# A change to a kernel

A Trainium2 kernel in raw Bass. Each change is traced through the code before it is run; then its result is given, and at the end why.

## The inputs

The reference program's inputs, by name, type and shape:

~~~text
x: float32 [8, 256, 256]
ctx_1024: float32 [8, 256, 256]
fside_Bx1xSxS2_0: float32 [8, 1, 256, 256]
L0_attn_in_proj_w: float32 [256, 1288]
L0_attn_conv_weight: float32 [768, 1, 4]
L0_attn_conv_bias: float32 [768]
L0_attn_dt_bias: float32 [8]
L0_attn_A_log: float32 [8]
L0_attn_D_param: float32 [8]
L0_attn_norm_weight: float32 [512]
L0_attn_out_proj_w: float32 [512, 256]
L0_xattn_Wq: float32 [1024, 256]
L0_xattn_Wk: float32 [1024, 256]
L0_xattn_Wv: float32 [1024, 256]
L0_xattn_Wo: float32 [256, 1024]
L0_ffn_g1: float32 [256]
L0_ffn_g2: float32 [256]
L0_ffn_wq: float32 [256, 256]
L0_ffn_wk: float32 [256, 64]
L0_ffn_wv: float32 [256, 64]
L0_ffn_wo: float32 [256, 256]
L0_ffn_gate: float32 [256, 4]
L0_ffn_w1: float32 [4, 256, 768]
L0_ffn_w2: float32 [4, 768, 256]
L0_ffn_w3: float32 [4, 256, 768]
~~~

## The kernel

This version passes the check below. Parts that the changes do not touch are left out, as marked.

~~~python
from contextlib import ExitStack
import numpy as np
import concourse.bass as bass
from concourse import mybir
F32 = mybir.dt.float32
I32 = mybir.dt.int32
FR = mybir.dt.float32r
ALU = mybir.AluOpType
ACT = mybir.ActivationFunctionType
AX_X = mybir.AxisListType.X
P = 128
B, S, D = 8, 256, 256
KD = D // P
TOK = B * S
GT = 4
NG = TOK // (P * GT)
GN = GT * P
QT = S // P
DI, NST, NH, HD, TAPS = 512, 128, 8, 64, 4
XT = DI // P
CT = XT + 2
PROJ = 2 * DI + 2 * NST + NH
# ... lines 23 to 32 left out
NE, HID = 4, 3 * D
# ... lines 34 to 36 left out
C_ID, C_UPTO, C_AFTER, C_CAUSAL, C_ROW, C_LOW = 0, 128, 256, 384, 640, 644
# ... lines 38 to 62 left out
def semaphores(nc, ctx, stage, names):
    return {n: ctx.enter_context(nc.semaphore(f"{stage}_{n}")) for n in names.split()}
# ... lines 65 to 67 left out
def split_matmul(pe, out, a, b, start, stop):
    (ah, al), (bh, bl) = a, b
    pe.matmul(out, ah, bl, start=start, stop=False)
    pe.matmul(out, al, bh, start=False, stop=False)
    return pe.matmul(out, ah, bh, start=False, stop=stop)
# ... lines 73 to 126 left out
def keep_busy(pe, bank, K, n):
    for _ in range(n):
        pe.matmul(bank[:].rearrange("p (a b) -> p a b", b=P), K["identr"][:],
                  K["identr"][:].unsqueeze(1).to_broadcast([P, GN // P, P]), start=True, stop=True)
# ... lines 131 to 144 left out
def load_weights(nc, ctx, I, W, RAWS, K, XN, ps, stored):
# ... lines 146 to 151 left out
    with ExitStack() as own:
# ... lines 153 to 159 left out
        def _(sp):
            sp.dma_start(XN[:], I["x"][0]).then_inc(s["x_in"], 16)
            sp.dma_start(raw[:, :, CONV], I["win"][:, :, CONV]).then_inc(s["win_conv_in"], 16)
            sp.dma_start(raw[:, :, GATE], I["win"][:, :, GATE]).then_inc(s["win_gate_in"], 16)
# ... lines 164 to 167 left out
            sp.sem_inc(stored, 32)
# ... lines 169 to 173 left out
        def _(act):
# ... lines 175 to 185 left out
            for k in range(KD):
                act.wait_ge(s["x_turned"], k + 1)
                part_high(act, K["uh"][:, k, :], ps[k][:]).then_inc(s["x_high"], 1)
        @block.vector
        def _(dve):
# ... lines 191 to 197 left out
            for k in range(KD):
                dve.wait_ge(s["x_high"], k + 1)
                part_low(dve, K["ul"][:, k, :], ps[k][:], K["uh"][:, k, :]).then_inc(s["x_low"], 1)
# ... lines 201 to 204 left out
            dve.tensor_scalar(K["nw"][:], K["nw"][:], float(DI) ** 0.5, None, ALU.mult).then_inc(s["constants_ready"], 1)
            ch.sync()
    return s
def project_values(pe, bank, n, context, W):
    t, half = n // 2, n % 2
    for k in range(KD):
        ins = split_matmul(pe, bank[:], [x[:, k, t * P:(t + 1) * P] for x in context],
                           [w[:, k, half * 512:(half + 1) * 512] for w in W["wv"]], k == 0, k == KD - 1)
    return ins
def gate_logits(pe, bank, K, W, ready):
    (hh, hl), gate = K["h"], W["gate"]
    for t in range(GT):
        for k in range(KD):
# ... lines 218 to 223 stand in the diff
            return own.enter_context(nc.sbuf_tensor(f"a_{name}{g}", shape, dt))
        xs = sb("xs", [P, CT, GN])
        context_high, context_low = K["context"]
        yh, yl = sb("yh", [P, GT, XT, P], FR), sb("yl", [P, GT, XT, P], FR)
        y = sb("y", [P, 2, DI])
        st, nt = sb("st", [P, GT, 6]), sb("nt", [P, 3, GT])
        uh, ul = K["uh"], K["ul"]
        cv, th = sb("cv", [P, 3, GN]), sb("th", [P, 2, GN])
        zg = sb("zg", [P, GT, DI])
        dtf = th[0:NH, 1, :]
        v, r, e, den, zz, z2, acc, dt, a = (sb(n, [P, GT, NH]) for n in "v r e den zz z2 acc dt a".split())
        av = sb("av", [P, 2, NH, P])
        lm = sb("lm", [P, 2, NH, P])
        gm = sb("gm", [P, 2, P])
        g01 = sb("g01", [P, P])
        dec = sb("dec", [P, GT, NH])
        xd = sb("xd", [P, 2, DI])
# ... lines 241 to 253 stand in the diff
        @block.sync
        def _(sp):
            sp.dma_start(CX[0][:], I["ctxT"][g]).then_inc(s["next_ctx"], 16)
            sp.dma_start(CX[1][:], I["mask"][g]).then_inc(s["next_mask"], 16)
            sp.wait_ge(s["x_times_dt"], 1)
            clear(sp, last)
            sp.wait_ge(s["next_ctx"], 16)
            sp.wait_ge(s["next_mask"], 16)
        @block.gpsimd
        def _(pool):
            ch = Chain(pool, s["rates_chain"])
            if g == 0:
                for k in range(XT):
# ... lines 267 to 272 left out
            ch.link(pool.tensor_tensor(zz[:], e[:], den[:], ALU.mult))
            ch.link(pool.tensor_tensor(z2[:], zz[:], zz[:], ALU.mult))
            ch.link(pool.tensor_scalar(acc[:], z2[:], 1.0 / 15, None, ALU.mult))
            for m in (13, 11, 9, 7, 5, 3):
                ch.link(pool.tensor_scalar(acc[:], acc[:], 1.0 / m, None, ALU.add))
                ch.link(pool.tensor_tensor(acc[:], acc[:], z2[:], ALU.mult))
            ch.link(pool.tensor_scalar(acc[:], acc[:], 1.0, 2.0, ALU.add, ALU.mult))
# ... lines 280 to 325 stand in the diff
                    pe.wait_ge(s["x_times_dt"], t - 1)
                for k in range(XT):
                    ins = pe.transpose(T[t % 2][:, k * P:(k + 1) * P], xs[:, k, t * P:(t + 1) * P], ident)
                ins.then_inc(s["x_turned"], 1)
                if t == 0:
                    pe.wait_ge(s["decay_rates"], 1)
                else:
                    pe.wait_ge(s["small_bank_read"], t)
                pe.matmul(SM[:, 0:P], xs[:, XT, t * P:(t + 1) * P], xs[:, XT + 1, t * P:(t + 1) * P], start=True, stop=True)
                if c:
                    pe.matmul(SM[:, P:2 * P], xs[:, XT, (t - 1) * P:t * P], xs[:, XT + 1, t * P:(t + 1) * P],
                              start=True, stop=True)
                ins = pe.matmul(SM[:, 2 * P:2 * P + NH], upto if c else after, a[:, t, :], start=True, stop=True)
                ins.then_inc(s["chunk_scores"], 1)
                pe.wait_ge(s["decays_masked"], t + 1)
                for i, bank in enumerate(DB):
                    if t:
                        pe.wait_ge(s["decays_exp"], 2 * t - 1 + i)
                    elif i == 0:
                        pe.wait_ge(s["z_gated"], GT)
                    ins = pe.matmul(bank[:], after, av[:, t % 2, i * HH:(i + 1) * HH, :], start=True, stop=True)
                    ins.then_inc(s["decay_sums_half"], 1)
                pe.wait_ge(s["decay_sums_half"], 2 * t + 2)
                pe.sem_inc(s["decay_sums"], 1)
            def mid(t):
# ... lines 351 to 354 left out
                for k in range(XT):
                    pe.matmul(J[t % 2][:, k * P:(k + 1) * P], xs[:, k, t * P:(t + 1) * P], K["dd"][:, k, :], start=k == 0, stop=False)
                pe.wait_ge(s["scores_decayed"], t + 1)
                for h in range(NH):
                    ins = pe.matmul(J[t % 2][:, h * HD:(h + 1) * HD], lm[:, t % 2, h, :], xd[:, t % 2, h * HD:(h + 1) * HD],
                                    start=False, stop=h == NH - 1)
                ins.then_inc(s["y_product"], 1)
                if t % QT:
# ... lines 363 to 365 left out
                    pe.matmul(YO[:], g01[:], xdd[:], start=True, stop=True).then_inc(s["state_product"], 1)
            def turn(t):
                pe.wait_ge(s["y_gated"], t + 1)
                pe.wait_ge(s["x_times_dt"], min(t + 3, GT))
                if t >= 2:
                    pe.wait_ge(s["y_low"], t - 1)
                for k in range(XT):
                    ins = pe.transpose(T[t % 2][:, k * P:(k + 1) * P], y[:, t % 2, k * P:(k + 1) * P], ident)
                ins.then_inc(s["y_turned"], 1)
            def project(t):
# ... lines 376 to 378 left out
                for k in range(XT):
                    ins = split_matmul(pe, OUT[t][:, 0:D], (yh[:, t, k, :], yl[:, t, k, :]),
                                       [w[:, k, :] for w in W["wout"]], k == 0, k == XT - 1)
# ... lines 382 to 389 left out
            if g == 0:
                pe.wait_ge(w["mamba_low"], 1)
            project(0)
            turn(GT - 1)
            for t in range(1, GT):
                project(t)
            pe.wait_ge(s["context_low"], 1)
# ... lines 397 to 408 stand in the diff
                if t >= 2:
                    act.wait_ge(s["decay_sums"], t - 1)
                for h in range(NH):
                    ins = act.activation(av[:, t % 2, h, :], upto, ACT.Copy, scale=a[:, t, h:h + 1])
                ins.then_inc(s["decays_masked"], 1)
# ... lines 414 to 427 stand in the diff
                    act.activation(e[:], e[:], ACT.Exp).then_inc(s["exp_dt"], 1)
                if n >= 1:
                    act.wait_ge(s["conv_done"], n)
# ... lines 431 to 440 stand in the diff
            def squares(t):
                act.wait_ge(s["y_gated"], t + 1)
                if t:
                    act.wait_ge(s["y_squares"], t)
                act.activation(sq, y[:, t % 2, :], ACT.Square, accum_out=ss[:, t:t + 1]).then_inc(s["y_squares"], 1)
            def split_high(i):
                n, k = SPLIT[i]
                act.wait_ge(*((w["wout_scaled"], 1) if n == "wout" else (w[f"{n}_in"], 16)))
                act.activation(piece_of(W[n][0], n, k, SIZE[n]), piece_of(RAWS[n], n, k, SIZE[n]),
                               ACT.Copy).then_inc(w["mamba_high"], 1)
            for t in range(GT):
                if t >= 2:
                    act.wait_ge(s["y_product"], t - 1)
                for j, bank in enumerate(DB):
                    act.wait_ge(s["decay_sums_half"], 2 * t + j + 1)
                    act.activation(lm[:, t % 2, j * HH:(j + 1) * HH, :], bank[:], ACT.Exp).then_inc(s["decays_exp"], 1)
                act.wait_ge(s["small_bank_read"], t + 1)
                act.activation(dec[:, t, :], dec[:, t, :], ACT.Exp).then_inc(s["chunk_decays_exp"], 1)
                if t + 2 < GT:
                    masks(t + 2)
# ... lines 461 to 467 left out
            act.wait_ge(s["next_ctx"], 16)
            act.wait_ge(s["y_product"], GT)
            act.activation(context_high[:], CX[0][:].rearrange("p k n -> p (k n)"), ACT.Copy).then_inc(s["context_high"], 1)
# ... lines 471 to 473 left out
        def _(dve):
# ... lines 475 to 489 left out
            def split_low(i):
                n, k = SPLIT[i]
                dve.wait_ge(w["mamba_high"], i + 1)
                dve.tensor_tensor(piece_of(W[n][1], n, k, SIZE[n]), piece_of(RAWS[n], n, k, SIZE[n]),
                                  piece_of(W[n][0], n, k, SIZE[n]).bitcast(F32), ALU.subtract).then_inc(w["mamba_low"], 1)
            convolve(0)
            dve.wait_ge(s["dt_turned"], 1)
# ... lines 497 to 511 left out
            def front(t):
# ... lines 513 to 519 left out
                dve.tensor_copy(dec[:, t, :], SM[:, 2 * P:2 * P + NH]).then_inc(s["small_bank_read"], 1)
                if t >= 2:
                    dve.wait_ge(s["y_product"], t - 1)
                dve.tensor_tensor(heads(xd[:, t % 2, :]), heads(T[t % 2][:]), wide(dt[:, t, :]), ALU.mult).then_inc(s["x_times_dt"], 1)
            def decays(t):
# ... lines 525 to 527 left out
                if t % QT:
                    dve.wait_ge(s["chunk_decays_exp"], t)
                    dve.wait_ge(s["x_times_dt"], t)
# ... lines 531 to 534 left out
            def mid(t):
                dve.wait_ge(s["z_gated"], t + 1)
# ... lines 537 to 540 left out
                if t % QT:
                    dve.wait_ge(s["state_product"], t // QT + 1)
                    dve.wait_ge(s["chunk_decays_exp"], t + 1)
                    dve.tensor_tensor(heads(yo), heads(YO[:]), wide(dec[:, t, :]), ALU.mult).then_inc(s["state_part"], 1)
# ... lines 545 to 547 left out
                else:
                    dve.tensor_tensor(y[:, t % 2, :], zg[:, t, :], J[t % 2][:], ALU.mult).then_inc(s["y_gated"], 1)
# ... lines 550 to 553 left out
            for i in range(GT + 1):
                if i < GT:
                    if i == 0:
# ... lines 557 to 561 left out
                        dve.wait_ge(last["stored"], 32)
                        dve.wait_ge(s["decay_rates"], 1)
# ... lines 564 to 575 left out
            for t in range(GT):
                dve.wait_ge(s["out_projected"], t + 1)
                dve.scalar_tensor_tensor(out=XG[:, t, :], in0=OUT[t][:, 0:D], scalar=rs[:, t:t + 1],
                                         in1=XN[:, t, :], op0=ALU.mult, op1=ALU.add).then_inc(s["residual_added"], 1)
                dve.wait_ge(s["residual_added"], t + 1)
# ... lines 581 to 587 left out
def stage_cross(nc, ctx, g, W, RAWS, K, XN, XG, CX, KL, ps, s, w, last):
    with ExitStack() as own:
        def sb(name, shape, dt=F32):
            return own.enter_context(nc.sbuf_tensor(f"b_{name}{g}", shape, dt))
# ... lines 592 to 595 left out
        uh, ul = K["uh"], K["ul"]
# ... lines 597 to 613 left out
        TB = (PJ, PJ, PJ, PJ, T2[0], T2[1], PJ, T2[0])
        RB = (*S3, O2[0])
# ... lines 616 to 638 left out
        def _(sp):
            clear(sp, last)
            for j in range(ET):
                sp.wait_ge(s["k_high"], j + 1)
                if j >= 2:
                    sp.wait_ge(s["scores_ready"], 4 * (j - 1))
# ... lines 645 to 658 left out
        def _(pool):
            pool.memset(va[:, :, :, XD], 1.0).then_inc(s["ones_set"], 1)
            for i, (n, k) in enumerate(SPLIT):
                pool.wait_ge(w["cross_high"], i + 1)
                pool.tensor_tensor(piece_of(W[n][1], n, k, SIZE[n]), piece_of(RAWS[n], n, k, SIZE[n]),
                                   piece_of(W[n][0], n, k, SIZE[n]).bitcast(F32), ALU.subtract).then_inc(w["cross_low"], 1)
        @block.tensor
        def _(pe):
            def project_v(n):
                bank = (PJ, *S3)[n % 4]
                pe.wait_ge(s["v_placed_by_scalar"], n - 3)
                project_values(pe, bank, n, c, W).then_inc(s["v_projected"], 1)
# ... lines 671 to 681 left out
            def scores(n):
# ... lines 683 to 696 left out
                ins.then_inc(s["scores_ready"], 1)
# ... lines 698 to 720 left out
            def turn_heads(i):
                t, h = i % GT, i // GT
                if TB[i] in TB[:i]:
                    pe.wait_ge(s["heads_low"], i - TB[:i][::-1].index(TB[i]))
# ... lines 725 to 741 left out
            pe.wait_ge(s["ones_set"], 1)
# ... lines 743 to 787 left out
        def _(act):
            def place_v(n):
                t, half, bank = n // 2, n % 2, (PJ, *S3)[n % 4]
# ... lines 791 to 807 left out
            def high(i):
# ... lines 809 to 811 left out
                act.activation(heads(0, i % GT), TB[i][:].rearrange("p (k n) -> p k n", k=4), ACT.Copy).then_inc(s["heads_high"], 1)
            place_v(0)
            act.wait_ge(s["x_turned"], 1)
            for k in range(KD):
                part_high(act, uh[:, k, :], T2[k][:]).then_inc(s["x_high"], 1)
# ... lines 817 to 848 left out
        def _(dve):
            ch = Chain(dve, s["chain"])
            def place_v(n):
                t, half, bank = n // 2, n % 2, (PJ, *S3)[n % 4]
                dve.wait_ge(s["v_projected"], n - 3)
                dve.tensor_copy(va[:, t, half * 8:half * 8 + 8, 0:XD],
                                bank[:].rearrange("p (h d) -> p h d", h=8)).then_inc(s["v_placed_by_vector"], 1)
            def masked(n):
                b = n // 2 % 2
                dve.wait_ge(s["scores_ready"], n + 1)
# ... lines 859 to 897 left out
            for k in range(KD):
                dve.wait_ge(s["x_high"], k + 1)
                part_low(dve, ul[:, k, :], T2[k][:], uh[:, k, :]).then_inc(s["x_low"], 1)
# ... lines 901 to 917 left out
            def add(t):
                dve.wait_ge(s["out_projected"], GT + t + 1)
                dve.tensor_tensor(XG[:, t, :], XG[:, t, :], RB[t][:, 0:D], ALU.add).then_inc(s["residual_added"], 1)
                dve.wait_ge(s["residual_added"], t + 1)
# ... lines 922 to 929 left out
def stage_attention(nc, ctx, g, I, W, K, XN, XG, RAW, rows_of, ps, s, weights_in, last):
    weights, at_rows, at_out = rows_of
    with ExitStack() as own:
        def sb(name, shape, dt=F32):
            return own.enter_context(nc.sbuf_tensor(f"c_{name}{g}", shape, dt))
# ... lines 935 to 937 left out
        xr = sb("xr", [P, GT, D])
# ... lines 939 to 947 left out
        uh, ul = K["uh"], K["ul"]
# ... lines 949 to 967 left out
        BB, SB, TB, OB = ps[0], ps[1:4], ps[4:6], ps[6:8]
        RB = (*SB, OB[0])
# ... lines 970 to 990 left out
        def _(sp):
            sp.dma_start(XN[:], I["x"][(g + 1) % NG]).then_inc(s["next_x_in"], 16)
# ... lines 993 to 1000 left out
            sp.wait_ge(s["residual_added"], GT)
            sp.dma_start(at_out[g], XG[:]).then_inc(s["stored"], 16)
            sp.wait_ge(s["h_normed"], GT)
            sp.dma_start(at_rows[g], xr[:]).then_inc(s["stored"], 16)
        @block.gpsimd
        def _(pool):
            pool.memset(v[:, :, :, AD], 1.0).then_inc(s["ones_set"], 1)
            pool.tensor_copy(repeat[:], identr.bitcast(F32).rearrange("p (a d) -> p a d", d=AD).unsqueeze(2)
                             .to_broadcast([P, 2 * AKV, 2 * REP, AD])).then_inc(s["repeat_set"], 1)
            for t in range(GT):
                pool.wait_ge(s["qk_high"], 2 * t + 2)
                q = rot[:, t % 2, 0:AH * AD].rearrange("p (g d) -> p g d", g=AKV)
                k = rot[:, t % 2, AH * AD:NR * AD].rearrange("p (g d) -> p g d", g=AKV)
                pool.tensor_tensor(ks[:, t, :, 1, :], k, ks[:, t, :, 0, :].bitcast(F32), ALU.subtract).then_inc(s["qk_low"], 1)
                pool.tensor_tensor(qs[:, t, :, 1, :], q, qs[:, t, :, 0, :].bitcast(F32), ALU.subtract).then_inc(s["qk_low"], 1)
            for hf in range(2):
                pool.wait_ge(s["first_q_placed"], hf + 1)
# ... lines 1018 to 1020 left out
            for m in range(1, AKV):
                pool.wait_ge(s["built_placed"], 3 * m - 2)
                if m >= 2:
                    pool.wait_ge(s["scores_ready"], PER * (m - 1))
# ... lines 1025 to 1028 left out
        def _(pe):
# ... lines 1030 to 1038 left out
            def turn_first(hf):
                pe.wait_ge(s["qk_low"], 2 * QT * (hf + 1))
# ... lines 1041 to 1047 left out
                ins.then_inc(s["first_q_built"], 1)
            def repeat_first(hf):
                pe.wait_ge(s["k_copied"], hf + 1)
                if hf:
                    pe.wait_ge(s["first_kv_placed"], hf)
# ... lines 1053 to 1055 left out
                ins.then_inc(s["first_kv_built"], 1)
            def build(i):
                m, what = i // 3 + 1, i % 3
                if i:
                    pe.wait_ge(s["built_placed"], i)
                else:
                    pe.wait_ge(s["first_q_placed"], 2)
                    pe.wait_ge(s["first_masked"], 2 * FIRST)
# ... lines 1064 to 1070 left out
            def scores(n):
                m, b, r = where(n)
                if m == 0:
                    if r < FIRST:
                        pe.wait_ge(s["first_masked"], FIRST * b + r + 1)
                    else:
                        pe.wait_ge(s["q_masked"], (REP - FIRST) * b + r + 1 - FIRST)
                    if r == 0:
                        pe.wait_ge(s["first_kv_placed"], b + 1)
                else:
                    if n % PER == 0:
                        pe.wait_ge(s["built_placed"], 3 * m)
                    if n % PER < REP:
                        pe.wait_ge(s["q_masked"], REP * m + r + 1)
                if n < 3:
                    pe.wait_ge(s["v_copied"], n + 2)
# ... lines 1087 to 1093 left out
                ins.then_inc(s["scores_ready"], 1)
# ... lines 1095 to 1112 left out
            def turn_half(hf, src, bank, done):
                for k in range(KD):
                    for t in range(QT):
                        ins = pe.transpose(bank[:, (k * QT + t) * P:(k * QT + t + 1) * P],
                                           src[:, hf * QT + t, k * P:(k + 1) * P], ident)
                ins.then_inc(done, 1)
            pe.wait_ge(s["ones_set"], 1)
            pe.wait_ge(s["repeat_set"], 1)
# ... lines 1121 to 1123 left out
            pe.wait_ge(s["v_copied"], 1)
# ... lines 1125 to 1129 left out
            for n in range(NHD + 1):
# ... lines 1131 to 1138 left out
                if n in NEXT:
                    k = NEXT.index(n)
                    if k == 0:
                        pe.wait_ge(s["built_placed"], 3 * AKV - 3)
                        pe.wait_ge(s["next_normed"], GT)
                    else:
                        pe.wait_ge(s["next_low"], k)
                    for t in range(GT):
                        ins = pe.transpose(BB[:, t * P:(t + 1) * P], xr[:, t, k * P:(k + 1) * P], ident)
                    ins.then_inc(s["next_turned"], 1)
                if n == NHD - 2:
                    pe.wait_ge(s["heads_normalised"], (NHD - REP) // 2)
                    turn_half(0, ot, BB, s["heads_turned"])
            def project(t):
                pe.wait_ge(s["heads_low"], t // QT + 1)
                for k in range(KD):
                    ins = split_matmul(pe, RB[t][:, 0:D], (oh[:, k, t * P:(t + 1) * P], ol[:, k, t * P:(t + 1) * P]),
                                       [w[:, k, :] for w in W["awo"]], k == 0, k == KD - 1)
                ins.then_inc(s["out_projected"], 1)
            pe.wait_ge(s["scores_masked"], 2 * NHD)
            project(0)
# ... lines 1160 to 1174 stand in the diff
                act.wait_ge(s["y_turned"], k + 1)
                part_high(act, uh[:, k, :], TB[k][:], K["g1"][:, k:k + 1]).then_inc(s["y_high"], 1)
            def split(t):
                act.wait_ge(s["qk_rotated"], t + 1)
                q = rot[:, t % 2, 0:AH * AD].rearrange("p (g d) -> p g d", g=AKV)
                k = rot[:, t % 2, AH * AD:NR * AD].rearrange("p (g d) -> p g d", g=AKV)
                act.activation(ks[:, t, :, 0, :], k, ACT.Copy).then_inc(s["qk_high"], 1)
                act.activation(qs[:, t, :, 0, :], q, ACT.Copy).then_inc(s["qk_high"], 1)
# ... lines 1183 to 1185 left out
            def mask_first(hf, r):
                act.wait_ge(s["first_q_built"], hf + 1)
                act.activation(qv[:, 0, r, cols(hf)], QB[hf][:, 0:QT * P], ACT.Copy, scale=rows(r)).then_inc(s["first_masked"], 1)
            def place_first_q(hf):
                act.wait_ge(s["first_q_built"], hf + 1)
                act.activation(first_q(hf), QB[hf][:, 0:QT * P], ACT.Copy).then_inc(s["first_q_placed"], 1)
            def place_first_kv(hf):
                act.wait_ge(s["first_kv_built"], hf + 1)
                act.activation(kv[:, 0, :, cols(hf)], VB[hf][:].rearrange("p (c n) -> p c n", c=2),
                               ACT.Copy).then_inc(s["first_kv_placed"], 1)
            def built(i):
                m, what = i // 3 + 1, i % 3
                act.wait_ge(s["built_ready"], i + 1)
                if what == 0:
                    act.wait_ge(s["q_masked"], 2 * (REP - FIRST) + REP * (m - 1))
                    ins = act.activation(qb, BB[:], ACT.Copy)
                else:
                    if m >= 2:
                        act.wait_ge(s["scores_ready"], PER * (m - 1))
                    ins = act.activation(kv[:, m % 2, what - 1, :], BB[:], ACT.Copy)
                ins.then_inc(s["built_placed"], 1)
# ... lines 1207 to 1220 left out
            for n in range(NHD + 1):
# ... lines 1222 to 1228 left out
                if n >= 1 and n % 2:
# ... lines 1230 to 1233 left out
                    act.activation(pt[:, place % 4, :], TB[place % 2][:, 0:NB * P], ACT.Copy).then_inc(s["probs_placed_by_scalar"], 1)
                if n % PER in (1, 3, 5) and n // PER + 1 < AKV:
                    built(3 * (n // PER) + n % PER // 2)
                if n - 2 in NEXT:
                    k = NEXT.index(n - 2)
                    act.wait_ge(s["next_turned"], k + 1)
                    part_high(act, uh[:, k, :], BB[:]).then_inc(s["next_high"], 1)
                if n == NHD - 1:
                    act.wait_ge(s["heads_turned"], 1)
                    part_high(act, half(oh, 0), turned(BB)).then_inc(s["heads_high"], 1)
# ... lines 1244 to 1250 left out
            part_high(act, half(oh, 1), turned(TB[0])).then_inc(s["heads_high"], 1)
# ... lines 1252 to 1254 left out
            for hf in range(2):
                act.wait_ge(s["h_turned"], hf + 1)
                for k in range(KD):
                    part_high(act, half(oh, hf)[:, k, :], turned(TB[1 - hf])[:, k, :], K["g2"][:, k:k + 1]).then_inc(s["h_high"], 1)
        @block.vector
        def _(dve):
# ... lines 1261 to 1272 left out
            for k in range(KD):
                dve.wait_ge(s["y_high"], k + 1)
                part_low(dve, ul[:, k, :], TB[k][:], uh[:, k, :], K["g1"][:, k:k + 1]).then_inc(s["y_low"], 1)
# ... lines 1276 to 1279 left out
            for t in range(GT):
# ... lines 1281 to 1288 left out
                if t >= 2:
                    dve.wait_ge(s["qk_low"], 2 * (t - 1))
                dve.tensor_tensor(rot[:, t % 2, :], ra[:, t % 2, :], rb[:, t % 2, :], ALU.add).then_inc(s["qk_rotated"], 1)
                dve.tensor_copy(v[:, t, :, 0:AD],
                                ps[t][:, NR * AD:AQKV].rearrange("p (h d) -> p h d", d=AD)).then_inc(s["v_copied"], 1)
            def masked(n):
                dve.wait_ge(s["scores_ready"], n + 1)
# ... lines 1296 to 1302 left out
            def place(n):
# ... lines 1304 to 1306 left out
                dve.tensor_copy(pt[:, n % 4, :], TB[n % 2][:, 0:NB * P]).then_inc(s["probs_placed_by_vector"], 1)
# ... lines 1308 to 1317 left out
            def next_norm(step):
                if step < GT:
                    if step == 0:
                        dve.wait_ge(s["next_x_in"], 16)
# ... lines 1322 to 1334 left out
            for n in range(NHD + 3):
# ... lines 1336 to 1339 left out
                if n - 3 in NEXT:
                    k = NEXT.index(n - 3)
                    dve.wait_ge(s["next_high"], k + 1)
                    part_low(dve, ul[:, k, :], BB[:], uh[:, k, :]).then_inc(s["next_low"], 1)
# ... lines 1344 to 1347 left out
                if n == NHD:
                    dve.wait_ge(s["heads_high"], 1)
                    part_low(dve, half(ol, 0), turned(BB), half(oh, 0)).then_inc(s["heads_low"], 1)
            def add(t):
                dve.wait_ge(s["out_projected"], t + 1)
                dve.wait_ge(s["layer_norm_ready"], t + 1)
                dve.tensor_tensor(ln[:, t, :], ln[:, t, :], RB[t][:, 0:D], ALU.add).then_inc(s["h_ready"], 1)
            def add_x(t):
                dve.wait_ge(s["h_ready"], t + 1)
                dve.tensor_tensor(XG[:, t, :], XG[:, t, :], ln[:, t, :], ALU.add).then_inc(s["residual_added"], 1)
            def norm(hf):
# ... lines 1359 to 1361 left out
                for t in range(hf * QT, (hf + 1) * QT):
                    dve.tensor_scalar(xr[:, t, :], ln[:, t, :], rs[:, t:t + 1], float(D) ** 0.5,
                                      ALU.mult, ALU.mult).then_inc(s["h_normed"], 1)
            def low(hf):
                dve.wait_ge(s["h_high"], (hf + 1) * KD)
                for k in range(KD):
                    part_low(dve, half(ol, hf)[:, k, :], turned(TB[1 - hf])[:, k, :], half(oh, hf)[:, k, :],
                             K["g2"][:, k:k + 1]).then_inc(s["h_low"], 1)
# ... lines 1370 to 1372 left out
            part_low(dve, half(ol, 1), turned(TB[0]), half(oh, 1)).then_inc(s["heads_low"], 1)
# ... lines 1374 to 1384 left out
def stage_experts(nc, ctx, I, K, W, RAW, normed_rows, out, at_stage, ps, s, stored):
    with ExitStack() as own:
        def sb(name, shape, dt=F32):
            return own.enter_context(nc.sbuf_tensor("e_" + name, shape, dt))
# ... lines 1389 to 1405 left out
        ids, which = sb("ids", [P, SW], I32), sb("which", [P, SW], I32)
# ... lines 1407 to 1417 left out
        upto, after = K["const"][:, C_UPTO:C_UPTO + P], K["const"][:, C_AFTER:C_AFTER + P]
# ... lines 1419 to 1435 left out
        def _(sp):
            sp.wait_ge(stored, 32)
# ... lines 1438 to 1469 left out
        def _(pe):
# ... lines 1471 to 1503 left out
            def turn_hidden(n):
# ... lines 1505 to 1508 left out
                for m in range(HT):
                    bank, c = (HT0, m * P) if m < 4 else (HT1, (m - 4) * P)
# ... lines 1511 to 1546 left out
        def _(act):
            act.wait_ge(s["logits_ready"], 1)
# ... lines 1549 to 1552 left out
            act.wait_ge(stored, 32)
# ... lines 1554 to 1582 left out
        def _(dve):
# ... lines 1584 to 1675 left out
            def gated(n, bank, cols, silu_, done):
                dve.wait_ge(silu_, n + 1)
                dve.tensor_tensor(p3[:, n % 2, cols], th[:, n % 2, cols], bank, ALU.mult).then_inc(done, 1)
            def hidden_low(n):
                for i, (bank, m) in enumerate(((HT0[:], slice(0, 4)), (HT1[:, 0:END], slice(4, HT)))):
                    dve.wait_ge(s["hidden_high"], 2 * n + i + 1)
                    part_low(dve, hl[:, n % 2, m].rearrange("p a b -> p (a b)"), bank,
# ... lines 1683 to 1693 left out
            for n in range(SLOTS + 1):
# ... lines 1695 to 1701 left out
                if n + 1 < SLOTS:
                    x_low(n + 1)
                if n < SLOTS:
                    dve.wait_ge(s["up_mid"], n + 1)
                    gated(n, UC[:], slice(0, MID), s["first_silu"], s["first_ready"])
                if n:
                    scale_rows(n - 1)
                if n + FIRST_LOWS < len(BY_VECTOR):
                    low_piece(n + FIRST_LOWS)
            ch.sync()
SEM_A = ("context_high context_low v_projected next_ctx next_mask x_times_dt decay_rates decay_sums decays_masked dt_projected dt_copied dt_turned "
         "conv_done conv_projected z_projected conv_silu x_turned small_bank_read chunk_scores "
         "decays_exp z_gated decay_sums_half scores_decayed y_product x_decayed state_part "
         "state_product y_gated y_low y_turned residual_added out_projected conv_begun minus_abs_dt "
         "exp_dt y_high y_squares chunk_decays_exp logits_ready logits_copied den_inverted rates_chain chain")
SEM_B = ("probs_placed_by_scalar probs_placed_by_vector q_moved_even q_moved_odd k_moved_even k_moved_odd "
         "k_low_moved_even k_low_moved_odd q_low k_high ones_set v_placed_by_scalar v_placed_by_vector v_projected k_low qk_projected "
# ... lines 1719 to 1725 stand in the diff
         "h_turned y_high qk_rotated next_high heads_high h_ready h_squares h_high chain layer_norm_ready")
SEM_E = ("tables_in logits_ready logits_copied logits_shifted gate_exp chain chosen counted weights_rounded "
         "positions_ready lists_ready slots_ready weights_high weights_low_by_pool weights_low_by_vector "
         "gathered_0 gathered_1 gathered_2 x_turned x_high x_low up_first up_last up_mid first_tanh last_tanh "
         "first_silu last_silu last_ready first_ready hidden_turned hidden_high hidden_low down_ready rows_scaled scattered")
def decoder_layer(nc, I, out):
    with ExitStack() as ctx:
        def sb(name, shape, dt=F32):
            return ctx.enter_context(nc.sbuf_tensor(name, shape, dt))
        ps = [ctx.enter_context(nc.psum_tensor(f"bank{i}", [P, 512], F32)) for i in range(8)]
        K = {"const": sb("const", [P, C_N]), "g2": sb("g2", [P, KD]), "logits": sb("logits", [P, NT, NE])}
# ... lines 1737 to 1741 left out
        sC = semaphores(nc, ctx, "c", SEM_C)
        weights_in = ctx.enter_context(nc.semaphore("e_weights_in"))
        with ExitStack() as attn:
            sA = semaphores(nc, attn, "a", SEM_A)
            sB = semaphores(nc, attn, "b", SEM_B)
            def sb(name, shape, dt=F32):
                return attn.enter_context(nc.sbuf_tensor(name, shape, dt))
            at_weights = nc.sbuf_base
            W = {"gate": gate}
            RAWS = {"gate": nc.alloc_sbuf_tensor_at("raw_gate", [P, KD, NE], F32, offset=at_gate_low)}
            for n, shape in (("win", [P, KD, PROJ]), ("wout", [P, XT, D]), ("wq", [P, KD, XI]), ("wk", [P, KD, XI]),
# ... lines 1753 to 1757 left out
                W[n] = (high, sb(n + "_low", shape, FR))
# ... lines 1759 to 1762 left out
            K["uh"], K["ul"] = sb("uh", [P, KD, GN], FR), sb("ul", [P, KD, GN], FR)
# ... lines 1764 to 1769 left out
            CX = sb("context", [P, KD, GN]), sb("mask", [P, GT, S])
# ... lines 1771 to 1774 left out
            K["context"] = [nc.alloc_sbuf_tensor_at(f"context_{n}", [P, KD * GN], FR, offset=at_stage + i * 4 * KD * GN)
                            for i, n in enumerate(("high", "low"))]
# ... lines 1777 to 1816 left out
    I = {n: nc.dram_tensor(f"in_{n}", a.shape, F32, kind="ExternalInput").ap()
                           for n, a in ((n, arrays[f"in_{n}"]) for n in laid)}
# ... lines 1819 to 1822 left out
~~~

## The check

Each version is built for the chip and then run in the instruction-level simulator with its race detector on. The run must end, and the outputs must be finite and agree with the reference within bounds. A version can fail by a data race, a semaphore race, a deadlock, NaN or inf, wrong values, a read of memory that it has not written, or a refusal by the build. The simulator fills memory that was never written with NaN and refuses most reads of bytes that still belong to an earlier tile.

## Change 1, to the kernel above

~~~diff
--- before.py
+++ after.py
@@ -218,6 +218,23 @@
             ins = split_matmul(pe, bank[:, t * NE:(t + 1) * NE], [x[:, k, t * P:(t + 1) * P] for x in (hh, hl)],
                                [w[:, k, :] for w in gate], k == 0, k == KD - 1)
     ins.then_inc(ready, 1)
+ORDER = [XT, XT + 1, *range(XT)]
+def project_dt(pe, bank, K, W):
+    for k in range(KD):
+        ins = split_matmul(pe, bank[0:NH, :], [w[:, k, PROJ - NH:PROJ] for w in W["win"]],
+                           (K["uh"][:, k, :], K["ul"][:, k, :]), k == 0, k == KD - 1)
+    return ins
+def project_conv(pe, bank, n, K, W):
+    w0 = DI + ORDER[n] * P
+    for k in range(KD):
+        ins = split_matmul(pe, bank[:], [w[:, k, w0:w0 + P] for w in W["win"]],
+                           (K["uh"][:, k, :], K["ul"][:, k, :]), k == 0, k == KD - 1)
+    return ins
+def project_gate(pe, bank, t, K, W):
+    for k in range(KD):
+        ins = split_matmul(pe, bank[:], (K["uh"][:, k, t * P:(t + 1) * P], K["ul"][:, k, t * P:(t + 1) * P]),
+                           [w[:, k, 0:DI] for w in W["win"]], k == 0, k == KD - 1)
+    return ins
 def stage_mamba(nc, ctx, g, I, W, RAWS, K, XN, XG, CX, ps, s, w, last):
     with ExitStack() as own:
         def sb(name, shape, dt=F32):
@@ -241,13 +258,14 @@
         xdd = sb("xdd", [P, DI])
         yo, sq = cv[:, 0, :], th[:, 0, :]
         ss, rs, rstd = sb("ss", [P, GT]), sb("rs", [P, GT]), sb("rstd", [P, GT])
-        T, J, DB, YO, SM = ps[0:2], ps[2:4], ps[4:6], ps[6], ps[7]
-        ZB = (YO, DB[1], T[1], DB[0])
+        J, T, DB, YO, SM = ps[0:2], ps[2:4], ps[4:6], ps[6], ps[7]
+        ZB = (T[0], YO, DB[1], DB[0])
         OUT = (*DB, SM, YO)
         ident = K["const"][:, C_ID:C_ID + P]
         upto, after = K["const"][:, C_UPTO:C_UPTO + P], K["const"][:, C_AFTER:C_AFTER + P]
-        ORDER = [XT, XT + 1, *range(XT)]
+        AHEAD = 2 if g else 0
         HH = NH // 2
+        EARLY_MASKS = 2
         SIZE = {n: W[n][0].shape[1] * W[n][0].shape[2] for n in LATE}
         SPLIT = pieces(IN_MAMBA, SIZE) if g == 0 else []
         block = own.enter_context(nc.Block())
@@ -280,46 +298,47 @@
             ch.link(pool.tensor_tensor(acc[:], acc[:], zz[:], ALU.mult))
             ch.link(pool.tensor_tensor(dt[:], acc[:], r[:], ALU.add))
             pool.tensor_tensor(a[:], dt[:], K["A"][:].unsqueeze(1).to_broadcast([P, GT, NH]), ALU.mult).then_inc(s["decay_rates"], 1)
+            pool.wait_ge(s["decay_rates"], 1)
+            for t in range(EARLY_MASKS):
+                if t >= 2:
+                    pool.wait_ge(s["decay_sums"], t - 1)
+                for h in range(NH):
+                    ins = pool.tensor_scalar(av[:, t % 2, h, :], upto, a[:, t, h:h + 1], None, ALU.mult)
+                ins.then_inc(s["decays_masked"], 1)
             pool.wait_ge(s["context_high"], 1)
             pool.tensor_tensor(context_low[:], CX[0][:].rearrange("p k n -> p (k n)"), context_high[:].bitcast(F32),
                                ALU.subtract).then_inc(s["context_low"], 1)
         @block.tensor
         def _(pe):
-            def dt_projection():
-                for k in range(KD):
-                    ins = split_matmul(pe, SM[0:NH, :], [w[:, k, PROJ - NH:PROJ] for w in W["win"]],
-                                       (uh[:, k, :], ul[:, k, :]), k == 0, k == KD - 1)
-                ins.then_inc(s["dt_projected"], 1)
             def turn_dt():
                 pe.wait_ge(s["dt_copied"], 1)
                 for t in range(GT):
                     ins = pe.transpose(SM[:, t * NH:(t + 1) * NH], dtf[:, t * P:(t + 1) * P], ident[0:NH, 0:NH])
                 ins.then_inc(s["dt_turned"], 1)
-            dt_projection()
-            for n in range(CT):
+            if g == 0:
+                project_dt(pe, SM, K, W).then_inc(s["dt_projected"], 1)
+            else:
+                project_gate(pe, ZB[2], 2, K, W).then_inc(s["z_projected"], 1)
+                turn_dt()
+                project_gate(pe, ZB[3], 3, K, W).then_inc(s["z_projected"], 1)
+            for n in range(AHEAD, CT):
                 if n >= 2:
                     pe.wait_ge(s["conv_done"], n - 1)
-                w0 = DI + ORDER[n] * P
-                for k in range(KD):
-                    ins = split_matmul(pe, J[n % 2][:], [w[:, k, w0:w0 + P] for w in W["win"]],
-                                       (uh[:, k, :], ul[:, k, :]), k == 0, k == KD - 1)
-                ins.then_inc(s["conv_projected"], 1)
-                if n == 0:
+                project_conv(pe, J[n % 2], n, K, W).then_inc(s["conv_projected"], 1)
+                if g:
+                    if n == AHEAD:
+                        gate_logits(pe, T[1], K, W, s["logits_ready"])
+                elif n == 0:
                     turn_dt()
                 elif n <= GT:
-                    t = n - 1
-                    for k in range(KD):
-                        ins = split_matmul(pe, ZB[t][:], (uh[:, k, t * P:(t + 1) * P], ul[:, k, t * P:(t + 1) * P]),
-                                           [w[:, k, 0:DI] for w in W["win"]], k == 0, k == KD - 1)
-                    ins.then_inc(s["z_projected"], 1)
-            if g:
-                gate_logits(pe, T[0], K, W, s["logits_ready"])
+                    project_gate(pe, ZB[n - 1], n - 1, K, W).then_inc(s["z_projected"], 1)
             def front(t):
                 c = t % QT
                 if t == 0:
                     pe.wait_ge(s["conv_done"], CT)
-                    keep_busy(pe, SM, K, 9)
+                    keep_busy(pe, SM, K, 3)
                     pe.wait_ge(s["conv_silu"], CT)
+                    pe.wait_ge(s["z_gated"], 1)
                     if g:
                         pe.wait_ge(s["logits_copied"], 1)
                 if t >= 2:
@@ -397,12 +416,13 @@
             if g == 0:
                 pe.wait_ge(w["mamba_low"], 3)
             for n in range(4):
-                ins = project_values(pe, (*T, *J)[n], n, [x[:].rearrange("p (k n) -> p k n", k=KD) for x in K["context"]], W)
+                ins = project_values(pe, ps[n], n, [x[:].rearrange("p (k n) -> p k n", k=KD) for x in K["context"]], W)
             ins.then_inc(s["v_projected"], 1)
             pe.wait_ge(s["v_projected"], 1)
         @block.scalar
         def _(act):
-            act.wait_ge(s["dt_projected"], 1)
+            if g == 0:
+                act.wait_ge(s["dt_projected"], 1)
             act.activation(dtf, SM[0:NH, :], ACT.Copy).then_inc(s["dt_copied"], 1)
             def masks(t):
                 act.wait_ge(s["decay_rates"], 1)
@@ -414,14 +434,15 @@
             for n in range(CT + 1):
                 if n < CT:
                     f = ORDER[n]
-                    act.wait_ge(s["conv_projected"], n + 1)
+                    if n >= AHEAD:
+                        act.wait_ge(s["conv_projected"], n + 1 - AHEAD)
                     if n >= 3:
                         act.wait_ge(s["conv_silu"], n - 2)
                     act.activation(cv[:, n % 3, :], J[n % 2][:], ACT.Identity, bias=K["tapb"][:, f:f + 1],
                                    scale=K["taps"][:, f, TAPS - 1:TAPS]).then_inc(s["conv_begun"], 1)
                 if g and n == CT:
                     act.wait_ge(s["logits_ready"], 1)
-                    act.activation(K["logits"][:, (g - 1) * GT:g * GT, :], T[0][:, 0:GT * NE].rearrange("p (t e) -> p t e", e=NE),
+                    act.activation(K["logits"][:, (g - 1) * GT:g * GT, :], T[1][:, 0:GT * NE].rearrange("p (t e) -> p t e", e=NE),
                                    ACT.Copy).then_inc(s["logits_copied"], 1)
                 if n == 1:
                     act.wait_ge(s["minus_abs_dt"], 1)
@@ -431,10 +452,9 @@
                     act.activation(xs[:, ORDER[n - 1], :], cv[:, (n - 1) % 3, :], ACT.Silu, scale=2.0).then_inc(s["conv_silu"], 1)
                 if 2 <= n < GT + 2:
                     t = n - 2
-                    act.wait_ge(s["z_projected"], t + 1)
+                    if t >= AHEAD:
+                        act.wait_ge(s["z_projected"], t + 1 - AHEAD)
                     act.activation(zg[:, t, :], ZB[t][:], ACT.Silu).then_inc(s["z_gated"], 1)
-                if n >= CT - 1:
-                    masks(n - CT + 1)
             def high(t):
                 act.wait_ge(s["y_turned"], t + 1)
                 part_high(act, yh[:, t].rearrange("p k n -> p (k n)"), T[t % 2][:]).then_inc(s["y_high"], 1)
@@ -1160,15 +1180,25 @@
             project(1)
             pe.wait_ge(s["heads_normalised"], NHD // 2)
             turn_half(1, ot, TB[0], s["heads_turned"])
+            if g < NG - 1:
+                pe.wait_ge(s["next_low"], KD)
+                project_dt(pe, OB[1], K, W)
             project(2)
             project(3)
-            for hf in range(2):
-                if hf:
-                    keep_busy(pe, OB[1], K, 12)
-                pe.wait_ge(s["h_normed"], QT * (hf + 1))
-                turn_half(hf, xr, TB[1 - hf], s["h_turned"])
             if g < NG - 1:
-                keep_busy(pe, OB[1], K, 10)
+                project_conv(pe, BB, 0, K, W)
+            pe.wait_ge(s["h_normed"], QT)
+            turn_half(0, xr, TB[1], s["h_turned"])
+            if g < NG - 1:
+                project_conv(pe, RB[0], 1, K, W)
+                project_gate(pe, RB[1], 0, K, W)
+            else:
+                keep_busy(pe, OB[1], K, 12)
+            pe.wait_ge(s["h_normed"], GT)
+            turn_half(1, xr, TB[0], s["h_turned"])
+            if g < NG - 1:
+                project_gate(pe, OB[0], 1, K, W).then_inc(s["next_projected"], 1)
+                pe.wait_ge(s["next_projected"], 1)
         @block.scalar
         def _(act):
             for k in range(KD):
@@ -1719,7 +1749,7 @@
          "scores_masked scores_ready probs_exp probs_turned heads_normalised values_ready heads_low "
          "heads_turned x_turned x_low out_projected q_high heads_high "
          "x_high chain residual_added")
-SEM_C = ("first_q_built first_q_placed first_kv_built first_kv_placed first_masked v_copied next_x_in residual_added stored h_low ones_set repeat_set qk_high qk_low built_placed scores_ready "
+SEM_C = ("next_projected first_q_built first_q_placed first_kv_built first_kv_placed first_masked v_copied next_x_in residual_added stored h_low ones_set repeat_set qk_high qk_low built_placed scores_ready "
          "q_masked y_normed y_turned y_low qkv_projected built_ready scores_masked "
          "probs_exp probs_placed_by_scalar probs_placed_by_vector probs_turned heads_normalised values_ready "
          "k_turned k_copied next_normed next_low next_turned heads_turned heads_low out_projected h_normed "
~~~

### Trace

1. Hunks in order.
 - New helpers `project_dt`, `project_conv`, `project_gate`; `ORDER` becomes global.
 - `stage_mamba` banks: J = ps0-1, T = ps2-3, `ZB = (T[0], YO, DB[1], DB[0])` = ps2, ps6, ps5, ps4; new `AHEAD` and `EARLY_MASKS = 2`.
 - Pool gains masks 0 and 1 into `av`, incrementing `decays_masked`.
 - Tensor queue of mamba: for g > 0 only gate 2, gate 3 and conv 2..5 remain; `gate_logits` moves to T[1]; `keep_busy` shrinks to 3; a `z_gated` wait is added.
 - `project_values` now writes `ps[n]`.
 - Scalar queue of mamba: waits shifted by `AHEAD`, logits read from T[1], first two masks removed.
 - Attention tensor queue: dt, conv 0, conv 1, gate 0 and gate 1 of the next group into ps7, ps0, ps1, ps2, ps6.
 - `SEM_C` gains `next_projected`.

2. Do the handed-over banks agree? Attention has `BB, SB, TB, OB = ps[0], ps[1:4], ps[4:6], ps[6:8]` and `RB = (*SB, OB[0])`. dt goes to OB[1] = ps7 = SM. Conv 0 goes to BB = ps0 = J[0], conv 1 to RB[0] = ps1 = J[1]. Gate 0 goes to RB[1] = ps2 = ZB[0], gate 1 to OB[0] = ps6 = ZB[1]. All five match.

3. Are those banks free when written? ps7: `pe.wait_ge(s["heads_normalised"], NHD // 2)` stands before `project_dt`, and later projections use ps3 and ps6. ps0: `project(0)` waits `heads_low` 1, after the half-0 reads of BB, and `next_low` KD covers the next-group reads. ps1 and ps2 are read by `add(0)` and `add(1)`; `h_normed` QT follows the norm of rows made by those adds, in lines partly left out. ps6 is read by `add(3)`, and `h_normed` GT precedes gate 1. TB[1] and TB[0] take `turn_half` as before. No conflict follows from the printed lines.

4. Are the operands ready? `uh` and `ul` of the next group are complete at `pe.wait_ge(s["next_low"], KD)`, ahead of `project_dt`. `W["win"]` is the dictionary entry mamba uses, and attention reads `W["awo"]` from its own W. Each helper starts its group at k == 0 and stops at k == KD - 1, one group per bank, so the Trainium skill's warning about two open groups sharing a bank does not apply. The dt output sits on 8 partitions from 0, as before.

5. Does the next block see finished products? The last gate increments `next_projected`, and the tensor queue waits on it before its block ends. The Trainium skill's TensorE page says matmuls start and complete in program order, so this covers the earlier four. The block boundary itself lies in left-out code; the removal of `dt_projected` for g > 0 rests on it.

6. Counts for g > 0. Conv 2 increments `conv_projected` to 1, and the scalar queue at n = 2 waits 2 + 1 - 2 = 1; at n = 5 it waits 4 and four arrive. Gates: t = 2 waits 1, t = 3 waits 2, and two arrive. Tensor conv 2 waits `conv_done` 1, conv 5 waits 4; convolutions 0 and 1 come from ps0 and ps1. The body of `convolve` is left out; a wait there on `conv_projected` cannot be checked. For g = 0, AHEAD is 0 and all waits are the old ones.

7. Could mamba start deadlock? The scalar queue copies dt at once, so `turn_dt` passes. Vector runs `convolve(0)` and then needs `dt_turned`, supplied after gate 2. Scalar n = 1 needs `minus_abs_dt`, which follows. Conv 2 needs only `conv_done` 1. No cycle appears.

8. Reused banks inside mamba. T[0] holds gate 0 until `pe.wait_ge(s["z_gated"], 1)` in `front(0)`. T[1] holds the logits until `logits_copied`, waited in `front(0)` before `front(1)` uses it. DB[0] and DB[1] hold gates until `pe.wait_ge(s["z_gated"], GT)` at t = 0, i = 0. YO is read as gate 1 before that same count, and its first state product is later. At the end, ps0-1 were J, released by `y_gated` 4 in `turn(GT - 1)`; release of ps2-3 lies in the partly left-out `project`.

9. The pool masks as operands: `av` and `upto` are SBUF, `a[:, t, h:h + 1]` is a [P, 1] SBUF scalar, and `pool.wait_ge(s["decay_rates"], 1)` orders its write. The values equal the old `Copy` with a scale. GpSimd touches no PSUM here.

10. Who increments `decays_masked` now? Pool does so for t = 0 and t = 1. The scalar queue still does so through `if t + 2 < GT: masks(t + 2)`, for masks 2 and 3. Total 4, and the tensor queue waits `t + 1`, so the total agrees. The order of the four increments is a separate question.

11. Trip t = 0: Pool finishes mask 0, count 1. Tensor passes `decays_masked` 1, makes both decay banks, and does `pe.sem_inc(s["decay_sums"], 1)`. Scalar at t = 0 waits `decay_sums_half` 1 and 2, then `small_bank_read` 1, then `masks(2)` waits `decay_sums` 1. All of these depend on `front(0)`, and `decay_sums_half` 1 and 2 and `decay_sums` 1 also on Pool mask 0. Then `masks(2)` increments `decays_masked`.

12. Does anything hold that increment behind Pool mask 1? Pool's loop has no handshake after mask 0: its eight mask-1 instructions simply follow. Neither `small_bank_read` 1 nor `decay_sums` 1 counts mask 1. Vector waits `decay_rates`, which precedes both masks. Suppose Pool is delayed after mask 0: scalar's mask 2 raises the count from 1 to 2.

13. Consequence: `front(1)` executes `pe.wait_ge(s["decays_masked"], t + 1)` with value 2. It is meant to see masks 0 and 1, but masks 0 and 2 also satisfy it. Tensor would then read `av[:, 1, ...]` without Pool's mask-1 writes being ordered before it. Does mask 2 come after that wait by some other route? `masks(2)` needs `decay_sums` 1, raised at the end of `front(0)`'s work, and nothing from `front(1)`. The wait and the increment are unordered.

14. In the old code all masks came from one in-order scalar queue, so count 2 could only mean mask 1. The split into two engines on one semaphore removes that. Likely timing finishes Pool's masks well before, during the convolutions, so values would probably be right; the ambiguity stays on every schedule.

15. Remaining slot check: mask 2 overwrites `av[:, 0, ...]` after `decay_sums` 1, so that slot is safe. For t = 2 the wait is 3, which needs at least one increment of each engine but can likewise be met by Pool 1 and scalar 2 in principle. `next_projected` is incremented once, by one engine, and belongs to the attention set passed for clearing.

16. Weighing: bank handover and shifted counts close on printed lines, with `convolve` unseen. The fault met first is the `decays_masked` wait of value 2 in group 0, which Pool's second or scalar's first increment can satisfy. The unsafe read of `av` is its consequence and depends on delay, so the forecast is a semaphore race.

Verdict before the run: it fails with a semaphore race (chance of passing: 12 in 100).

### Result

The version failed with a semaphore race.

~~~text
SemaphoreRace: PE (I-419) waits for semaphore $158 a_decays_masked >= 2, which can be met by Pool (I-311) (incremented it to 2) and also by Activation (I-679) (incremented it to 3): on hardware the wait may pass after either.
~~~

## Trying a fix

Steps 12 and 13 found it: PE's wait for `a_decays_masked` >= 2 should count Pool's masks 0 and 1, but Activation's mask 2, which raises it to 3 in the message, is unordered with both. `masks(t)` must first wait for the `t` earlier masks.

~~~diff
--- before.py
+++ after.py
@@ -427,4 +427,5 @@
             def masks(t):
                 act.wait_ge(s["decay_rates"], 1)
+                act.wait_ge(s["decays_masked"], t)
                 if t >= 2:
                     act.wait_ge(s["decay_sums"], t - 1)
~~~

Activation's first increment now follows both of Pool's, so counts 1 and 2 belong to Pool, 3 and 4 to Activation. Pool's two masks need nothing from the scalar loop, so the added wait closes no cycle, and for t = 3 the count includes Activation's own mask 2. The total stays 4. The main risk is a second fault in the bank handover or in the left-out `convolve`, which may have lain behind this one. Chance of passing: 84 in 100.

The patched version passed the check.

The run confirms that Activation's wait on `decays_masked` closes the ambiguity; no chip run was made. The patch cures the fault and keeps Pool's early masks, but mask 2 can no longer overlap Pool's mask 1. The cause's "unordered with both" is false of mask 0: `decay_sums` 1 already puts mask 2 after it. The added wait for 3 before mask 3 was not tested alone.

## Why change 1 failed

For a wait for at least a count, where every increment is 1 as here, an increment outside the count is safe only when it is ordered after the wait or after the increments that the wait counted. Mask 2 was ordered after neither PE's wait for 2 nor Pool's mask 1. In the original kernel all four masks came from the one scalar queue, so 2 meant mask 1.

On a chip nothing orders the read of `av[:, 1, ...]` after Pool's write if mask 2 comes first. That needs Pool's mask 1 to lag behind a long chain; it is not run.

The trace in hindsight. The forecast was right, and steps 10 to 13 decided it. The counts recompute: four convolutions with waits 1 to 4, two gates with waits 1 and 2, four masks in all. Step 15's second case, wait 3 met by Pool 1 and scalar 2, also holds: mask 3 needs `decay_sums_half` 4, `small_bank_read` 2 and `decay_sums` 2, and `front(1)` can supply these after passing its wait on masks 0 and 2. The patched version removes it too, since mask 2 now follows Pool's mask 1. Step 6's "all waits are the old ones" holds only for the waits shifted by `AHEAD`: `pe.wait_ge(s["z_gated"], 1)` in `front(0)` is new in group 0 as well.

Steps 3, 5, 6 and 8 rested partly on left-out lines, as did step 15 on the clearing of `next_projected`. The patched version keeps those lines of the change, so the simulator accepts the bank handover and shifted counts; the chip is not run.

To carry over. When part of a loop's work moves to another engine, check whether both engines now increment the same semaphore, and for each wait whether some increment that it does not count is ordered neither after the wait nor after the increments that it counts; if there is one, order it after the counted increments, as the patch does, or after the wait, or give each engine its own semaphore and recount the waits.
